# A change to a kernel

A Trainium2 kernel in raw Bass. Each change is traced through the code before it is run; then its result is given, and at the end why.

## The inputs

From the reference program:

~~~python
kernel_name = 'mk_prb_d1_jaxref_r8_9d3cb8'
~~~

The reference program's inputs, by name, type and shape:

~~~text
L0_attn_x: float32 [2, 512, 256]
L0_attn_w_y: float32 [256, 256]
L0_attn_b_y: float32 [256]
L0_attn_w_x: float32 [256, 256]
L0_attn_b_x: float32 [256]
L0_attn_conv_w: float32 [4, 256]
L0_attn_conv_b: float32 [256]
L0_attn_a_param: float32 [256]
L0_attn_w_ig: float32 [256, 256]
L0_attn_b_ig: float32 [256]
L0_attn_w_ag: float32 [256, 256]
L0_attn_b_ag: float32 [256]
L0_attn_w_out: float32 [256, 256]
L0_attn_b_out: float32 [256]
L0_ffn_w1: float32 [682, 256]
L0_ffn_w3: float32 [682, 256]
L0_ffn_w2: float32 [256, 682]
~~~

## The kernel

This version passes the check below. Parts that the changes do not touch are left out, as marked.

~~~python
from contextlib import ExitStack
import concourse.bass as bass
from concourse import mybir
P = 128
SEQS, SEQ = 2, 512
TOKENS = SEQS * SEQ
D = 256
HIDDEN = 682
TAPS = 4
KC = D // P
TILES = SEQ // P
FULL = HIDDEN // P
TAIL = HIDDEN - FULL * P
HALF = 64
W3_AT = FULL * P + HALF
W13 = W3_AT + HIDDEN
EPS = 1e-5
WARM = 12
WEIGHTS = D * HIDDEN
B_Y, B_X, CONV_B, A_PARAM, B_IG, B_AG, CONV_W = (KC * i for i in range(7))
PARAMS = CONV_W + KC * TAPS
WX, WY, WIG, WAG, WOUT = range(5)
def build(nc: bass.Bass, x, dense, w13t, w2t, params, b_out, out):
    f32, f32r, bf16 = mybir.dt.float32, mybir.dt.float32r, mybir.dt.bfloat16
    ALU, ACT = mybir.AluOpType, mybir.ActivationFunctionType
    x_dram = x.rearrange("(s t p) d -> s p t d", s=SEQS, p=P)
    out_dram = out.rearrange("(s t p) d -> s p t d", s=SEQS, p=P)
    ctx = ExitStack()
    with ctx:
        def sb(name, shape, dt=f32):
            return ctx.enter_context(nc.sbuf_tensor(name, shape, dt))
        def sem(name):
            return ctx.enter_context(nc.semaphore(name))
        x_sb = sb("x_sb", [P, SEQS, TILES, D])
# ... lines 35 to 39 left out
        w_raw = sb("w_raw", [P, 5, KC, D])
        w_hi = sb("w_hi", [P, 5, KC, D], f32r)
        w_lo = sb("w_lo", [P, 5, KC, D], f32r)
# ... lines 43 to 47 left out
        mult = sb("mult", [P, SEQS, KC, SEQ])
# ... lines 49 to 52 left out
        ta = sb("ta", [P, SEQS, KC, SEQ])
# ... lines 54 to 56 left out
        gt = sb("gt", [P, SEQS, SEQ], f32r)
        gt_hi = sb("gt_hi", [P, SEQS, SEQ], f32r)
        RING = 3
# ... lines 60 to 74 left out
        gelu_in = sb("gelu_in", [P, 2])
        abs_sum = sb("abs_sum", [P, 4])
        thr = sb("thr", [P, 2, 2])
        scale = sb("scale", [P, 3])
        thr2 = sb("thr2", [P, 2])
        quarter = sb("quarter", [P, 1])
        s32 = sb("s32", [P, 1])
        w_flat = w_raw[:, :, :, :].rearrange("p m c n -> p (m c n)")
        silu = w_flat[:, 0:RING * SEQ].rearrange("p (r n) -> p r n", r=RING)
        silu_t = below[:, :, :].rearrange("p c n -> p (c n)").bitcast(f32)[:, 0:TOKENS]
        w13_flat = w13_raw[:, :, :].rearrange("p c n -> p (c n)")
        g = w13_flat[:, 0:RING * SEQ].rearrange("p (r n) -> p r n", r=RING)
        g_t = w13_flat[:, RING * SEQ:RING * SEQ + TOKENS]
        slot = [ctx.enter_context(nc.psum_tensor(f"slot{i}", [P, 2, SEQ], f32)) for i in range(4)]
        T_SLOT, X_SLOT, Y_SLOT = (0, 1), (2, 0), (3, 1)
        GX_SLOT, GA_SLOT = (2, 3), (0, 1)
        H_SLOT = ((2, 0, 1, 2, 0), (1, 2, 0, 1, 2))
        TAIL_SLOT = 3
        O_TILES = ((range(0, 2), range(2, 4)), (range(0, 2), range(2, 3), range(3, 4)))
        O_BANK = ((slot[3][:, 0], slot[3][:, 1]), (slot[0][:, 0], slot[0][:, 1], slot[1][:, 0]))
        S_BANK = (slot[1][:, 1], slot[2][:, 0], slot[2][:, 1])
        def state(s, c):
            return S_BANK[(KC * s + c) % len(S_BANK)]
        O_ALL = [(s, i) for s in range(SEQS) for i in range(len(O_TILES[s]))]
        sums13 = slot[3][:, 0, 0:2]
        sum2 = slot[2][:, 0, 0:2]
        WARM_SLOT = 3
        halves = (slice(0, SEQ // 2), slice(SEQ // 2, SEQ))
        def xt_bank(s, h):
            return slot[T_SLOT[s]][:, h].rearrange("p (c n) -> p c n", c=KC)
        x_loaded = [sem(f"x_loaded{i}") for i in range(TILES + 2)]
        w_loaded = [sem(f"w_loaded{m}") for m in range(5)]
        w1_loaded, w3_loaded = sem("w1_loaded"), sem("w3_loaded")
        w2_loaded = sem("w2_loaded")
        par_loaded, b_out_loaded = sem("par_loaded"), sem("b_out_loaded")
        gt_pads_set = sem("gt_pads_set")
        b_hi_set, b_split_set, b_placed = sem("b_hi_set"), sem("b_split_set"), sem("b_placed")
        out_stored = sem("out_stored")
        ones_set = sem("ones_set")
        consts_set, ident_set = sem("consts_set"), sem("ident_set")
# ... lines 115 to 122 left out
        wout_hi_set, wout_lo_set = sem("wout_hi_set"), sem("wout_lo_set")
        g_hi_end_set = sem("g_hi_end_set")
        sp_abs, sp_exp, sp_log, rate_set, half_b_set = (
            sem("sp_abs"), sem("sp_exp"), sem("sp_log"), sem("rate_set"), sem("half_b_set"))
        abs13_set, abs2_set, sum13_psum, sum2_psum = (
            sem("abs13_set"), sem("abs2_set"), sem("sum13_psum"), sem("sum2_psum"))
        thr_set, scale2_set, s2_ready = sem("thr_set"), sem("scale2_set"), sem("s2_ready")
        below_set, w13_q_set, w2_q_set = sem("below_set"), sem("w13_q_set"), sem("w2_q_set")
        xb_psum = sem("xb_psum")
        tap_set, tap_step, conv_set = sem("tap_set"), sem("tap_step"), sem("conv_set")
        conv_hi_set, conv_lo_set = sem("conv_hi_set"), sem("conv_lo_set")
        y_psum, y_set = sem("y_psum"), sem("y_set")
        gx_psum, ga_psum, tx_set, ta_set = sem("gx_psum"), sem("ga_psum"), sem("tx_set"), sem("ta_set")
        a_set, a2_set, mult_set, mult0_set = sem("a_set"), sem("a2_set"), sem("mult_set"), sem("mult0_set")
        nx_step, nx_set, nx1_set = sem("nx_step"), sem("nx_set"), sem("nx1_set")
        a_psum, h_set, hy_set = sem("a_psum"), sem("h_set"), sem("hy_set")
        h_psum, silu_set, g_set, g_hi_set, g_lo_set = (
            sem("h_psum"), sem("silu_set"), sem("g_set"), sem("g_hi_set"), sem("g_lo_set"))
        t_psum, silu_t_set, g_t_set, gt_hi_set, gt_lo_set = (
            sem("t_psum"), sem("silu_t_set"), sem("g_t_set"), sem("gt_hi_set"), sem("gt_lo_set"))
        hy_hi_set, hy_lo_set = sem("hy_hi_set"), sem("hy_lo_set")
        o_psum, o_set = sem("o_psum"), sem("o_set")
        ON_ACT = 2 * FULL - 2
        HJ = [(s, j) for s in range(SEQS) for j in range(FULL)]
        def store(queue, n):
            s, i = O_ALL[n]
            queue.wait_ge(o_set, n + 1)
            t = slice(O_TILES[s][i].start, O_TILES[s][i].stop)
            queue.dma_start(out_dram[s][:, t], x_sb[:, s, t]).then_inc(out_stored, 16)
        block = ctx.enter_context(nc.Block())
        @block.sync
        def _(sp):
            def square(m):
                sp.dma_start(w_raw[:, m], dense[m].rearrange("(c p) n -> p c n", p=P)).then_inc(w_loaded[m], 16)
            for t in range(TILES):
                sp.dma_start(x_sb[:, 0, t], x_dram[0][:, t]).then_inc(x_loaded[t], 16)
            square(WX)
            for i in range(2):
                t = slice(i * TILES // 2, (i + 1) * TILES // 2)
                sp.dma_start(x_sb[:, 1, t], x_dram[1][:, t]).then_inc(x_loaded[TILES + i], 16)
            square(WY)
            square(WIG)
            square(WAG)
            w13_dram = w13t.rearrange("(c p) n -> p c n", p=P)
            sp.dma_start(w13_raw[:, :, 0:HIDDEN], w13_dram[:, :, 0:HIDDEN]).then_inc(w1_loaded, 16)
            sp.dma_start(w13_raw[:, :, W3_AT:W13], w13_dram[:, :, HIDDEN:2 * HIDDEN]).then_inc(w3_loaded, 16)
            sp.dma_start(w2_raw[:, 0:FULL], w2t[0:FULL * P].rearrange("(j p) n -> p j n", p=P)).then_inc(w2_loaded, 16)
            sp.wait_ge(gaps_set, 2)
            sp.dma_start(w2_raw[0:TAIL, FULL], w2t[FULL * P:HIDDEN]).then_inc(w2_loaded, 16)
            sp.dma_start(w2_raw[HALF:HALF + TAIL, FULL], w2t[FULL * P:HIDDEN]).then_inc(w2_loaded, 16)
            square(WOUT)
            sp.dma_start(b_row[:, :], b_out.rearrange("(o d) -> o d", o=1)).then_inc(b_out_loaded, 16)
            sp.wait_ge(w2_q_set, 1)
            sp.wait_ge(b_split_set, 1)
            for k in range(2):
                sp.dma_start(w2_q[TAIL + k:TAIL + k + 1, FULL].bitcast(f32), b_split[:, k].bitcast(f32)).then_inc(b_placed, 16)
            for n in (0, 1, 2, 4):
                store(sp, n)
            sp.wait_ge(out_stored, 16 * len(O_ALL))
        @block.gpsimd
        def _(pool):
            nc.gpsimd.memset(ones[:, :], 1.0).then_inc(ones_set, 1)
            nc.gpsimd.memset(ident[:, :], 0.0).then_inc(consts_set, 1)
            nc.gpsimd.memset(w13_raw[:, :, HIDDEN:W3_AT], 0.0).then_inc(gaps_set, 1)
            nc.gpsimd.memset(w2_raw[:, FULL, :], 0.0).then_inc(gaps_set, 1)
            pool.wait_ge(consts_set, 1)
            nc.gpsimd.affine_select(out=ident[:, :], in_=ident[:, :], compare_op=ALU.not_equal, fill=1.0, base=0,
                                    pattern=[[-1, P]], channel_multiplier=1).then_inc(ident_set, 1)
            nc.gpsimd.memset(power[:, :], -0.5).then_inc(power_set, 1)
            nc.gpsimd.memset(abs_sum[:, 3:4], 0.0).then_inc(consts_set, 1)
            pool.wait_ge(gaps_set, 2)
            pool.wait_ge(ident_set, 1)
            pool.wait_ge(power_set, 1)
            pool.wait_ge(consts_set, 2)
            nc.gpsimd.memset(gt[32:HALF].bitcast(f32), 1.0).then_inc(gt_pads_set, 1)
            pool.wait_ge(gt_pads_set, 1)
            def square_hi(m):
                pool.wait_ge(w_loaded[m], 16)
                nc.gpsimd.tensor_copy(w_hi[:, m], w_raw[:, m]).then_inc(w_hi_set, 1)
            def square_lo(m, chunks=range(KC)):
                pool.wait_ge(w_hi_set, m + 1)
                c = slice(chunks.start, chunks.stop)
                nc.gpsimd.tensor_tensor(w_lo[:, m, c], w_raw[:, m, c], w_hi[:, m, c].bitcast(f32), ALU.subtract).then_inc(w_lo_set, len(chunks))
            def rates():
                pool.wait_ge(sp_log, 1)
                nc.gpsimd.tensor_scalar(sp_e[:, 0], par[:, A_PARAM:A_PARAM + KC], 0.0, None, ALU.max).then_inc(rate_set, 1)
                pool.wait_ge(rate_set, 1)
                nc.gpsimd.tensor_tensor(sp_e[:, 1], sp_e[:, 0], sp_e[:, 2], ALU.add).then_inc(rate_set, 1)
                pool.wait_ge(rate_set, 2)
                nc.gpsimd.tensor_scalar(a_rate[:, :], sp_e[:, 1], -4.0, None, ALU.mult).then_inc(rate_set, 1)
            def rstd_of(s, tiles, ready):
                pool.wait_ge(mv_set, TILES * s + tiles.stop)
                nc.gpsimd.tensor_scalar(v_eps[:, s, tiles], mv[:, s, tiles, 1], EPS, None, ALU.add).then_inc(v_set, 1)
                pool.wait_ge(v_set, ready)
                pool.wait_ge(power_set, 1)
                nc.gpsimd.tensor_tensor(rstd[:, s, tiles], v_eps[:, s, tiles], power[:, tiles], ALU.pow).then_inc(rstd_set, 1)
            def tap_biases():
                pool.wait_ge(par_loaded, 16)
                for k in range(TAPS):
                    nc.gpsimd.tensor_tensor(b_tap[:, k], par[:, CONV_W + KC * k:CONV_W + KC * (k + 1)], par[:, B_X:B_X + KC], ALU.mult).then_inc(b_tap_set, 1)
            def tap_sum(i):
                pool.wait_ge(b_tap_set, TAPS)
                if i:
                    pool.wait_ge(conv_c_set, i)
                sum_so_far = conv_c[:, i - 1] if i else par[:, CONV_B:CONV_B + KC]
                nc.gpsimd.tensor_tensor(conv_c[:, i], sum_so_far, b_tap[:, TAPS - 1 - i], ALU.add).then_inc(conv_c_set, 1)
            def half_biases():
                nc.gpsimd.tensor_scalar(half_b[:, :], par[:, B_IG:B_IG + 2 * KC], 0.5, None, ALU.mult).then_inc(half_b_set, 1)
            def lo_of_conv(s, c):
                pool.wait_ge(conv_hi_set, KC * s + c + 1)
                nc.gpsimd.tensor_tensor(conv_lo[:, s, c], conv[:, s, c], conv_hi[:, s, c].bitcast(f32), ALU.subtract).then_inc(conv_lo_set, 1)
            def lo_of_g(n):
                s, j = HJ[n]
                if n < ON_ACT:
                    pool.wait_ge(g_hi_set, n + 1)
                else:
                    pool.wait_ge(g_hi_end_set, n - ON_ACT + 1)
                nc.gpsimd.tensor_tensor(g_lo[:, j, s], g[:, n % RING], g_hi[:, j, s].bitcast(f32), ALU.subtract).then_inc(g_lo_set, 1)
            tap_biases()
            tap_sum(0)
            rstd_of(0, slice(0, TILES // 2), 1)
            rstd_of(0, slice(TILES // 2, TILES), 2)
            for i in range(1, TAPS):
                tap_sum(i)
            pool.wait_ge(xn_set, TILES)
            square_lo(WX)
            square_lo(WY, range(0, 1))
            rstd_of(1, slice(0, TILES // 2), 3)
            rstd_of(1, slice(TILES // 2, TILES), 4)
            pool.wait_ge(xn_set, 2 * TILES)
            square_lo(WY, range(1, KC))
            for m in (WIG, WAG):
                square_hi(m)
                square_lo(m)
            lo_of_conv(0, 0)
            pool.wait_ge(conv_lo_set, 1)
            nc.gpsimd.memset(gt[96:P].bitcast(f32), 0.0).then_inc(gt_pads_set, 1)
            pool.wait_ge(gt_pads_set, 2)
            lo_of_conv(0, 1)
            pool.wait_ge(wout_hi_set, 1)
            nc.gpsimd.tensor_tensor(w_lo[:, WOUT], w_raw[:, WOUT], w_hi[:, WOUT].bitcast(f32), ALU.subtract).then_inc(wout_lo_set, 1)
            half_biases()
            rates()
            lo_of_conv(1, 0)
            pool.wait_ge(b_hi_set, 1)
            nc.gpsimd.tensor_tensor(b_split[:, 1], b_row[:, :], b_split[:, 0].bitcast(f32), ALU.subtract).then_inc(b_split_set, 1)
            lo_of_conv(1, 1)
            for n in range(2 * FULL):
                lo_of_g(n)
            def gated_products(c):
                pool.wait_ge(mult0_set, 1)
                pool.wait_ge(nx_step, SEQS)
                pool.wait_ge(mult_set, KC + c + 1)
                nc.gpsimd.tensor_tensor(tx[:, 1, c], tx[:, 1, c], mult[:, 1, c], ALU.mult).then_inc(nx1_set, 1)
            for c in range(KC):
                gated_products(c)
            for s in range(SEQS):
                for c in range(KC):
                    pool.wait_ge(hy_hi_set, KC * s + c + 1)
                    nc.gpsimd.tensor_tensor(hy_lo[:, s, c], tx[:, s, c], hy_hi[:, s, c].bitcast(f32), ALU.subtract).then_inc(hy_lo_set, 1)
        @block.scalar
        def _(act):
            act.dma_start(par[:, :], params).then_inc(par_loaded, 16)
            def square_hi(m):
                act.wait_ge(w_loaded[m], 16)
                nc.scalar.activation(w_hi[:, m], w_raw[:, m], ACT.Copy).then_inc(w_hi_set, 1)
            def xt_hi_of(s):
                for h in range(2):
                    act.wait_ge(xt_psum, 2 * s + h + 1)
                    nc.scalar.activation(xt_hi[:, s, :, halves[h]], xt_bank(s, h), ACT.Copy).then_inc(xt_hi_set, 1)
            junk_a = tx[:, :, :, :].rearrange("p s c n -> p (s c n)")
            junk_b = ta[:, :, :, :].rearrange("p s c n -> p (s c n)")
            junk_c = g_hi[:, :, :, :].rearrange("p j s n -> p (j s n)")
            def abs_sum_of(src, chunks, junk, col, done):
                parts, n = src.shape[0], src.shape[-1]
                out = junk[0:parts, 0:chunks * n]
                if chunks > 1:
                    out = out.rearrange("p (c n) -> p c n", c=chunks)
                nc.scalar.activation(out, src, ACT.Abs, accum_out=abs_sum[0:parts, col:col + 1]).then_inc(done, 1)
# ... lines 302 to 308 left out
            def newest_tap(s):
                act.wait_ge(conv_c_set, TAPS)
                act.wait_ge(xb_psum, s + 1)
                k = TAPS - 1
                for c in range(KC):
                    nc.scalar.activation(conv[:, s, c, k:], slot[X_SLOT[s]][:, c, k:], ACT.Identity,
                                         scale=par[:, CONV_W + KC * k + c:CONV_W + KC * k + c + 1],
                                         bias=conv_c[:, k, c:c + 1]).then_inc(tap_set, 1)
            def gelu_of(s):
                act.wait_ge(y_psum, s + 1)
                for c in range(KC):
                    nc.scalar.activation(y[:, s, c], slot[Y_SLOT[s]][:, c], ACT.Gelu,
                                         bias=par[:, B_Y + c:B_Y + c + 1]).then_inc(y_set, 1)
            def silu_of(n):
                s, j = HJ[n]
                act.wait_ge(h_psum, n + 1)
                if n >= RING:
                    act.wait_ge(g_set, n - RING + 1)
                nc.scalar.activation(silu[:, n % RING], slot[H_SLOT[s][j]][:, 0], ACT.Silu,
                                     scale=scale[:, 0:1]).then_inc(silu_set, 1)
            def g_hi_of(n):
                s, j = HJ[n]
                act.wait_ge(g_set, n + 1)
                nc.scalar.activation(g_hi[:, j, s], g[:, n % RING], ACT.Copy).then_inc(g_hi_set, 1)
            def tail_hi(dst):
                act.wait_ge(g_t_set, 1)
                act.wait_ge(gt_pads_set, 2)
                nc.scalar.activation(dst.rearrange("p s n -> p (s n)"), g_t[HALF:HALF + TAIL], ACT.Copy).then_inc(gt_hi_set, 1)
            def conv_hi_of(s, c):
                act.wait_ge(conv_set, KC * s + c + 1)
                nc.scalar.activation(conv_hi[:, s, c], conv[:, s, c], ACT.Copy).then_inc(conv_hi_set, 1)
            def gate_x(s):
                act.wait_ge(half_b_set, 1)
                act.wait_ge(gx_psum, s + 1)
                for c in range(KC):
                    nc.scalar.activation(tx[:, s, c], slot[GX_SLOT[s]][:, c], ACT.Tanh,
                                         scale=0.5, bias=half_b[:, c:c + 1]).then_inc(tx_set, 1)
            def gate_a(s):
                act.wait_ge(ga_psum, s + 1)
                for c in range(KC):
                    nc.scalar.activation(ta[:, s, c], slot[GA_SLOT[s]][:, c], ACT.Tanh,
                                         scale=0.5, bias=half_b[:, KC + c:KC + c + 1]).then_inc(ta_set, 1)
            def decays(s):
                act.wait_ge(rate_set, 3)
                for c in range(KC):
                    act.wait_ge(ta_set, KC * s + c + 1)
                    nc.scalar.activation(ta[:, s, c], ta[:, s, c], ACT.Exp, scale=a_rate[:, c:c + 1],
                                         bias=a_rate[:, c:c + 1]).then_inc(a_set, 1)
            def mult_of(s, c):
                act.wait_ge(quarter_set, 1)
                act.wait_ge(a2_set, s + 1)
                if s == 0:
                    act.wait_ge(mult0_set, c + 2)
                dst = mult[:, 1, c] if s else state(0, c)
                nc.scalar.activation(dst[:, 1:], mult[:, s, c, 1:], ACT.Sqrt, scale=-0.25, bias=quarter[:, 0:1]).then_inc(mult_set, 1)
            def hy_hi_of(s, c):
                act.wait_ge(hy_set, KC * s + c + 1)
                act.wait_ge(ga_psum, s + 1)
                nc.scalar.activation(hy_hi[:, s, c], tx[:, s, c], ACT.Copy).then_inc(hy_hi_set, 1)
            square_hi(WX)
            xt_hi_of(0)
            square_hi(WY)
            act.wait_ge(quarter_set, 2)
            nc.scalar.activation(gelu_in[:, 1:2], gelu_in[:, 0:1], ACT.Gelu)
            newest_tap(0)
            xt_hi_of(1)
            act.wait_ge(w1_loaded, 16)
            abs_sum_of(w13_raw[:, :, 0:HIDDEN], KC, junk_a, 0, abs13_set)
            act.wait_ge(w3_loaded, 16)
            abs_sum_of(w13_raw[:, :, W3_AT:W13], KC, junk_b, 1, abs13_set)
            conv_hi_of(0, 0)
            act.wait_ge(w_loaded[WOUT], 16)
            nc.scalar.activation(w_hi[:, WOUT], w_raw[:, WOUT], ACT.Copy).then_inc(wout_hi_set, 1)
            newest_tap(1)
            conv_hi_of(0, 1)
            gelu_of(0)
            act.wait_ge(b_out_loaded, 16)
            nc.scalar.activation(b_split[:, 0], b_row[:, :], ACT.Copy).then_inc(b_hi_set, 1)
            conv_hi_of(1, 0)
            gelu_of(1)
# ... lines 389 to 400 left out
            silu_of(0)
            silu_of(1)
            act.wait_ge(t_psum, 1)
            act.wait_ge(w2_q_set, 1)
            nc.scalar.activation(silu_t[HALF:HALF + TAIL], slot[TAIL_SLOT][0:TAIL].rearrange("p s n -> p (s n)"), ACT.Silu,
                                 scale=scale[0:TAIL, 0:1]).then_inc(silu_t_set, 1)
            g_hi_of(0)
            for n in range(2, 2 * FULL):
                silu_of(n)
                if n <= ON_ACT:
                    g_hi_of(n - 1)
                if n == FULL - 1:
                    tail_hi(gt_hi[HALF:HALF + TAIL])
                if n == FULL + 2:
                    tail_hi(gt[0:TAIL])
            for s in range(SEQS):
                for c in range(KC):
                    mult_of(s, c)
            act.wait_ge(g_hi_end_set, 2)
            nc.scalar.activation(state(1, 0), ta[:, 1, 0], ACT.Copy).then_inc(a_psum, 1)
            hy_hi_of(0, 0)
            nc.scalar.activation(state(1, 1), ta[:, 1, 1], ACT.Copy).then_inc(a_psum, 1)
            hy_hi_of(0, 1)
            hy_hi_of(1, 0)
            hy_hi_of(1, 1)
            store(act, 3)
        @block.vector
        def _(dve):
            nc.vector.memset(quarter[:, :], 0.25).then_inc(quarter_set, 1)
            nc.vector.memset(mult[:, 1, :, 0:1], 0.5).then_inc(mult0_set, 1)
            nc.vector.memset(gelu_in[:, 0:1], 0.0).then_inc(quarter_set, 1)
            def statistics(s, tiles):
                for t in tiles:
                    nc.vector.bn_stats(stats[:, s, t], x_sb[:, s, t]).then_inc(stats_set, 1)
            def variance(s, tiles):
                for t in tiles:
                    dve.wait_ge(stats_set, TILES * s + t + 1)
                    nc.vector.bn_aggr(mv[:, s, t], stats[:, s, t]).then_inc(mv_set, 1)
            def normalise(s, tiles, ready):
                dve.wait_ge(rstd_set, ready)
                for t in tiles:
                    nc.vector.tensor_scalar(xn[:, s, t], x_sb[:, s, t], mv[:, s, t, 0:1], rstd[:, s, t:t + 1],
                                            ALU.subtract, ALU.mult).then_inc(xn_set, 1)
            def xt_lo_of(s, parts=range(2)):
                for h in parts:
                    dve.wait_ge(xt_hi_set, 2 * s + h + 1)
                    nc.vector.tensor_tensor(xt_lo[:, s, :, halves[h]], xt_bank(s, h), xt_hi[:, s, :, halves[h]].bitcast(f32), ALU.subtract).then_inc(xt_lo_set, 1)
            def threshold_13():
                dve.wait_ge(sum13_psum, 1)
                nc.vector.tensor_scalar(thr[:, 0], sums13, 0.5 / WEIGHTS, None, ALU.mult).then_inc(thr_set, 1)
                nc.vector.tensor_scalar(thr[:, 1], sums13, -0.5 / WEIGHTS, None, ALU.mult).then_inc(thr_set, 1)
                nc.vector.tensor_scalar(scale[:, 0:2], sums13, 1.0 / WEIGHTS, None, ALU.mult).then_inc(thr_set, 1)
            def ternary_13():
                dve.wait_ge(thr_set, 2)
                dve.wait_ge(gaps_set, 1)
                parts = (slice(0, W3_AT), slice(W3_AT, W13))
                for i, cols in enumerate(parts):
                    nc.vector.tensor_scalar(below[:, :, cols], w13_raw[:, :, cols], thr[:, 1, i:i + 1], None, ALU.is_lt).then_inc(below_set, 1)
                for i, cols in enumerate(parts):
                    dve.wait_ge(below_set, i + 1)
                    nc.vector.scalar_tensor_tensor(out=w13_q[:, :, cols], in0=w13_raw[:, :, cols], scalar=thr[:, 0, i:i + 1],
                                                   in1=below[:, :, cols], op0=ALU.is_gt, op1=ALU.subtract).then_inc(w13_q_set, 1)
            def threshold_2():
                dve.wait_ge(sum2_psum, 1)
                nc.vector.tensor_scalar(scale[:, 2:3], sum2[:, 0:1], sum2[:, 1:2], 1.0 / WEIGHTS, ALU.add, ALU.mult).then_inc(s2_ready, 1)
                nc.vector.tensor_scalar(thr2[:, 0:1], sum2[:, 0:1], sum2[:, 1:2], 0.5 / WEIGHTS, ALU.add, ALU.mult).then_inc(s2_ready, 1)
                nc.vector.tensor_scalar(thr2[:, 1:2], sum2[:, 0:1], sum2[:, 1:2], -0.5 / WEIGHTS, ALU.add, ALU.mult).then_inc(s2_ready, 1)
                dve.wait_ge(s2_ready, 1)
                dve.wait_ge(thr_set, 3)
                nc.vector.tensor_tensor(s32[:, :], scale[:, 1:2], scale[:, 2:3], ALU.mult).then_inc(scale2_set, 1)
            def first_columns(s, c):
                dve.wait_ge(conv_c_set, TAPS)
                dve.wait_ge(tap_set, KC * s + c + 1)
                k = TAPS - 1
                nc.vector.scalar_tensor_tensor(
                    out=conv[:, s, c, 0:k], in0=slot[X_SLOT[s]][:, c, 0:k],
                    scalar=par[:, CONV_W + KC * k + c:CONV_W + KC * k + c + 1],
                    in1=conv_c[:, 0:k, c], op0=ALU.mult, op1=ALU.add).then_inc(tap_step, 1)
            def older_taps(s, c):
                step = (TAPS - 1) * (KC * s + c)
                for i in range(1, TAPS):
                    k = TAPS - 1 - i
                    dve.wait_ge(tap_step, step + i)
                    nc.vector.scalar_tensor_tensor(
                        out=conv[:, s, c, i:], in0=slot[X_SLOT[s]][:, c, 0:SEQ - i],
                        scalar=par[:, CONV_W + KC * k + c:CONV_W + KC * k + c + 1],
                        in1=conv[:, s, c, i:], op0=ALU.mult, op1=ALU.add).then_inc(conv_set if i == TAPS - 1 else tap_step, 1)
            def ternary_w2():
                dve.wait_ge(s2_ready, 3)
                dve.wait_ge(w13_q_set, 2)
                b2 = below[:, :, :].rearrange("p c n -> p (c n)")[:, 0:(FULL + 1) * D].rearrange("p (j d) -> p j d", d=D)
                nc.vector.tensor_scalar(b2, w2_raw[:, :, :], thr2[:, 1:2], None, ALU.is_lt).then_inc(below_set, 1)
                dve.wait_ge(below_set, 3)
                nc.vector.scalar_tensor_tensor(out=w2_q[:, :, :], in0=w2_raw[:, :, :], scalar=thr2[:, 0:1], in1=b2,
                                               op0=ALU.is_gt, op1=ALU.subtract).then_inc(w2_q_set, 1)
            def g_of(n):
                s, j = HJ[n]
                if n == 0:
                    dve.wait_ge(scale2_set, 1)
                dve.wait_ge(silu_set, n + 1)
                if n >= RING:
                    dve.wait_ge(g_lo_set, n - RING + 1)
                nc.vector.scalar_tensor_tensor(out=g[:, n % RING], in0=silu[:, n % RING], scalar=s32[:, 0:1],
                                               in1=slot[H_SLOT[s][j]][:, 1], op0=ALU.mult, op1=ALU.mult).then_inc(g_set, 1)
            def g_hi_end(n):
                s, j = HJ[n]
                nc.vector.scalar_tensor_tensor(out=g_hi[:, j, s], in0=silu[:, n % RING], scalar=s32[:, 0:1],
                                               in1=slot[H_SLOT[s][j]][:, 1], op0=ALU.mult, op1=ALU.mult).then_inc(g_hi_end_set, 1)
            def gated_input(s):
                dve.wait_ge(tx_set, KC * (s + 1))
                nc.vector.scalar_tensor_tensor(out=tx[:, s], in0=tx[:, s], scalar=1.0, in1=conv[:, s],
                                               op0=ALU.add, op1=ALU.mult).then_inc(nx_step, 1)
            def squares(s):
                dve.wait_ge(a_set, KC * (s + 1))
                nc.vector.tensor_tensor(mult[:, s, :, 1:], ta[:, s, :, 1:], ta[:, s, :, 1:], ALU.mult).then_inc(a2_set, 1)
            def first_root(s, c):
                nc.vector.memset(state(s, c)[:, 0:1], 0.5).then_inc(mult0_set, 1)
            def gated_products(c):
                dve.wait_ge(nx_step, 1)
                dve.wait_ge(mult_set, c + 1)
                nc.vector.tensor_tensor(state(0, c), tx[:, 0, c], state(0, c), ALU.mult).then_inc(nx_set, 1)
            def scan(s, c):
                if s == 0:
                    dve.wait_ge(nx_set, c + 1)
                    a, nx = ta[:, 0, c], state(0, c)
                else:
                    dve.wait_ge(nx1_set, c + 1)
                    dve.wait_ge(a_psum, c + 1)
                    a, nx = state(1, c), tx[:, 1, c]
                nc.vector.tensor_tensor_scan(state(s, c), a, nx, 0.0, ALU.mult, ALU.add).then_inc(h_set, 1)
            def gated_output(s, c):
                dve.wait_ge(y_set, KC * s + c + 1)
                dve.wait_ge(h_set, KC * s + c + 1)
                nc.vector.tensor_tensor(tx[:, s, c], state(s, c), y[:, s, c], ALU.mult).then_inc(hy_set, 1)
            def output(n):
                s, i = O_ALL[n]
                dve.wait_ge(o_psum, n + 1)
                t = slice(O_TILES[s][i].start, O_TILES[s][i].stop)
                nc.vector.tensor_tensor(x_sb[:, s, t], O_BANK[s][i][:, 0:len(O_TILES[s][i]) * D].rearrange("p (t d) -> p t d", d=D),
                                        x_sb[:, s, t], ALU.add).then_inc(o_set, 1)
            def tail_product():
                dve.wait_ge(silu_t_set, 1)
                nc.vector.scalar_tensor_tensor(out=g_t[HALF:HALF + TAIL], in0=silu_t[HALF:HALF + TAIL], scalar=s32[HALF:HALF + TAIL, 0:1],
                                               in1=slot[TAIL_SLOT][HALF:HALF + TAIL].rearrange("p s n -> p (s n)"),
                                               op0=ALU.mult, op1=ALU.mult).then_inc(g_t_set, 1)
            def tail_lo():
                dve.wait_ge(gt_hi_set, 1)
                nc.vector.tensor_tensor(gt[HALF:HALF + TAIL].rearrange("p s n -> p (s n)"), g_t[HALF:HALF + TAIL],
                                        gt_hi[HALF:HALF + TAIL].rearrange("p s n -> p (s n)").bitcast(f32), ALU.subtract).then_inc(gt_lo_set, 1)
            tile_halves = (range(0, TILES // 2), range(TILES // 2, TILES))
            for i in range(2):
                for t in tile_halves[i]:
                    dve.wait_ge(x_loaded[t], 16)
                    statistics(0, [t])
                variance(0, tile_halves[i])
            for i in range(2):
                normalise(0, tile_halves[i], i + 1)
            xt_lo_of(0, [0])
            dve.wait_ge(x_loaded[TILES], 16)
            statistics(1, [0])
            xt_lo_of(0, [1])
            statistics(1, [1])
            variance(1, tile_halves[0])
            dve.wait_ge(x_loaded[TILES + 1], 16)
            statistics(1, tile_halves[1])
            variance(1, tile_halves[1])
            normalise(1, tile_halves[0], 3)
            first_columns(0, 0)
            normalise(1, tile_halves[1], 4)
            older_taps(0, 0)
            xt_lo_of(1)
            first_columns(0, 1)
            older_taps(0, 1)
            for c in range(KC):
                first_columns(1, c)
                older_taps(1, c)
            threshold_13()
            ternary_13()
            threshold_2()
            gated_input(0)
            gated_input(1)
            ternary_w2()
            squares(0)
            squares(1)
            g_of(0)
            g_of(1)
            tail_product()
            for n in range(2, ON_ACT):
                g_of(n)
                if n == FULL:
                    tail_lo()
            for n in range(ON_ACT, 2 * FULL):
                g_of(n)
                g_hi_end(n)
                dve.wait_ge(g_hi_end_set, n - ON_ACT + 1)
                first_root(0, n - ON_ACT)
            for s in range(SEQS):
                for c in range(KC):
                    if s == 0:
                        gated_products(c)
                    scan(s, c)
                    gated_output(s, c)
            for n in range(len(O_ALL)):
                output(n)
        @block.tensor
        def _(pe):
            def transposes(s, tiles):
                for t in tiles:
                    pe.wait_ge(xn_set, TILES * s + t + 1)
                    for c in range(KC):
                        mm = nc.tensor.transpose(xt_bank(s, 2 * t // TILES)[:, c, t * P % (SEQ // 2):t * P % (SEQ // 2) + P],
                                                 xn[:, s, t, c * P:(c + 1) * P], ident[:, :])
                    if 2 * (t + 1) % TILES == 0:
                        mm.then_inc(xt_psum, 1)
            def dense_terms(dst, m, terms, first, last, chunk_ready=None, chunks=range(KC)):
                for c in chunks:
                    if chunk_ready:
                        pe.wait_ge(chunk_ready[0], chunk_ready[1] + c)
                    for o in range(KC):
                        for i, (w, v) in enumerate(terms):
                            mm = nc.tensor.matmul(dst[:, o], w[:, m, c, o * P:(o + 1) * P], v[:, c], start=(first and i == 0 and c == 0),
                                                  stop=(last and i == len(terms) - 1 and c == KC - 1))
                return mm
            def dense_product(dst, m, hi, lo, done, hi_ready=None, lo_ready=None, between=None):
                dense_terms(dst, m, [(w_hi, hi), (w_lo, hi)], True, False, hi_ready)
                if between:
                    between()
                dense_terms(dst, m, [(w_hi, lo)], False, True, lo_ready).then_inc(done, 1)
            def hidden(n):
                s, j = HJ[n]
                for o, col in enumerate((j * P, W3_AT + TAIL + j * P)):
                    for c in range(KC):
                        for v in (xt_hi, xt_lo):
                            mm = nc.tensor.matmul(slot[H_SLOT[s][j]][:, o], w13_q[:, c, col:col + P], v[:, s, c],
                                                  start=(c == 0 and v is xt_hi), stop=(c == KC - 1 and v is xt_lo))
                mm.then_inc(h_psum, 1)
            def hidden_tail():
                for s in range(SEQS):
                    for c in range(KC):
                        for v in (xt_hi, xt_lo):
                            mm = nc.tensor.matmul(slot[TAIL_SLOT][:, s], w13_q[:, c, FULL * P:(FULL + 1) * P], v[:, s, c],
                                                  start=(c == 0 and v is xt_hi), stop=(c == KC - 1 and v is xt_lo))
                mm.then_inc(t_psum, 1)
            def out_tile(s, i, t):
                at = (t - O_TILES[s][i].start) * D
                return O_BANK[s][i][:, at:at + D]
            def down(s):
                for j in range(FULL + 1):
                    if j < FULL:
                        pe.wait_ge(g_lo_set, FULL * s + j + 1)
                    else:
                        pe.wait_ge(gt_hi_set, 2)
                        pe.wait_ge(gt_lo_set, 1)
                        pe.wait_ge(b_placed, 32)
                    for i, tiles in enumerate(O_TILES[s]):
                        for t in tiles:
                            rows = slice(t * P, (t + 1) * P)
                            parts = (g_hi[:, j], g_lo[:, j]) if j < FULL else (gt,)
                            for k, v in enumerate(parts):
                                nc.tensor.matmul(out_tile(s, i, t), v[:, s, rows], w2_q[:, j], start=(j == 0 and t == tiles.start and k == 0),
                                                 stop=False, skip_group_check=True)
            def project(s, banks):
                for c in range(KC):
                    for k, (v, w, ready) in enumerate(((hy_hi, w_hi, hy_hi_set), (hy_hi, w_lo, hy_hi_set), (hy_lo, w_hi, hy_lo_set))):
                        pe.wait_ge(ready, KC * s + c + 1)
                        for i in banks:
                            for t in O_TILES[s][i]:
                                mm = nc.tensor.matmul(out_tile(s, i, t), v[:, s, c, t * P:(t + 1) * P], w[:, WOUT, c],
                                                      start=False, stop=(c == KC - 1 and k == 2), skip_group_check=True)
                            if c == KC - 1 and k == 2:
                                mm.then_inc(o_psum, 1)
            def warm(count, cols):
                for _ in range(count):
                    nc.tensor.matmul(slot[WARM_SLOT][:, 0, 0:cols], ones[:, :], ones[:, 0:cols], start=True, stop=True)
# ... lines 675 to 681 left out
            def sums_of_w13():
                pe.wait_ge(abs13_set, 2)
                pe.wait_ge(y_set, KC)
                nc.tensor.matmul(sums13, ones[:, :], abs_sum[:, 0:2], start=True, stop=True).then_inc(sum13_psum, 1)
            def sum_of_w2():
                pe.wait_ge(abs2_set, 2)
                pe.wait_ge(tx_set, KC)
                nc.tensor.matmul(sum2, ones[:, :], abs_sum[:, 2:4], start=True, stop=True).then_inc(sum2_psum, 1)
            def first_x_terms(weights, part, ready, h):
                pe.wait_ge(ready, h + 1)
                for c in range(KC):
                    for o in range(KC):
                        for w in weights:
                            mm = nc.tensor.matmul(slot[X_SLOT[0]][:, o, halves[h]], w[:, WX, c, o * P:(o + 1) * P],
                                                  part[:, 0, c, halves[h]],
                                                  start=(part is xt_hi and h == 0 and c == 0 and w is w_hi),
                                                  stop=(part is xt_lo and h == 1 and c == KC - 1), skip_group_check=True)
                return mm
# ... lines 700 to 704 left out
            for h in range(2):
                first_x_terms((w_lo,), xt_hi, xt_hi_set, h)
            first_x_terms((w_hi,), xt_lo, xt_lo_set, 1).then_inc(xb_psum, 1)
            pe.wait_ge(w_hi_set, WY + 1)
            dense_terms(slot[Y_SLOT[0]], WY, [(w_hi, xt_hi[:, 0])], True, False)
# ... lines 710 to 718 left out
            pe.wait_ge(xt_lo_set, 4)
            dense_terms(slot[X_SLOT[1]], WX, [(w_hi, xt_lo[:, 1])], False, True).then_inc(xb_psum, 1)
            dense_product(slot[Y_SLOT[1]], WY, xt_hi[:, 1], xt_lo[:, 1], y_psum)
            def gate_bank(s, m, slots, o):
                terms = [(w, v, c) for w, v in ((w_hi, conv_hi), (w_lo, conv_hi), (w_hi, conv_lo)) for c in range(KC)]
                for i, (w, v, c) in enumerate(terms):
                    mm = nc.tensor.matmul(slot[slots[s]][:, o], w[:, m, c, o * P:(o + 1) * P], v[:, s, c],
                                          start=(i == 0), stop=(i == len(terms) - 1))
                return mm
            def gate_product(s, m, slots, done, between=None):
                pe.wait_ge(w_lo_set, KC * (m + 1))
                dense_product(slot[slots[s]], m, conv_hi[:, s], conv_lo[:, s], done,
                              (conv_hi_set, KC * s + 1), (conv_lo_set, KC * s + 1), between)
# ... lines 732 to 740 left out
            gate_product(1, WIG, GX_SLOT, gx_psum, sum_of_w2)
            pe.wait_ge(y_set, 2 * KC)
            gate_product(1, WAG, GA_SLOT, ga_psum)
            pe.wait_ge(w13_q_set, 2)
            pe.wait_ge(s2_ready, 3)
            hidden(0)
            pe.wait_ge(ta_set, KC)
            hidden(1)
            pe.wait_ge(tx_set, 2 * KC)
            hidden_tail()
            pe.wait_ge(ta_set, 2 * KC)
            hidden(2)
            pe.wait_ge(g_set, 1)
            hidden(3)
            pe.wait_ge(g_set, 2)
            hidden(4)
            pe.wait_ge(g_set, 3)
            hidden(5)
            pe.wait_ge(g_set, 4)
            hidden(6)
            pe.wait_ge(g_set, 5)
            hidden(7)
            pe.wait_ge(g_set, 6)
            hidden(8)
            pe.wait_ge(g_set, 7)
            hidden(9)
            pe.wait_ge(w2_q_set, 1)
            pe.wait_ge(g_t_set, 1)
            down(0)
            pe.wait_ge(g_hi_end_set, 1)
            down(1)
            pe.wait_ge(wout_lo_set, 1)
            project(0, range(len(O_TILES[0])))
            for i in range(len(O_TILES[1])):
                project(1, [i])
def kernel(L0_attn_x, L0_attn_w_y, L0_attn_b_y, L0_attn_w_x, L0_attn_b_x, L0_attn_conv_w, L0_attn_conv_b,
           L0_attn_a_param, L0_attn_w_ig, L0_attn_b_ig, L0_attn_w_ag, L0_attn_b_ag, L0_attn_w_out, L0_attn_b_out,
           L0_ffn_w1, L0_ffn_w3, L0_ffn_w2):
    import numpy as np
    import concourse.bacc as bacc
    from concourse.bass_utils import run_bass_kernel_spmd
    x = np.ascontiguousarray(L0_attn_x)
# ... lines 783 to 794 left out
    aps = [nc.dram_tensor(k, v.shape, mybir.dt.from_np(v.dtype), kind="ExternalInput").ap() for k, v in arrays.items()]
    out = nc.dram_tensor("out", (TOKENS, D), mybir.dt.float32, kind="ExternalOutput").ap()
# ... lines 797 to 800 left out
~~~

## The check

Each version is built for the chip and then run in the instruction-level simulator with its race detector on. The run must end, and the outputs must be finite and agree with the reference within bounds. A version can fail by a data race, a semaphore race, a deadlock, NaN or inf, wrong values, a read of memory that it has not written, or a refusal by the build. The simulator fills memory that was never written with NaN and refuses most reads of bytes that still belong to an earlier tile.

## Change 1, to the kernel above

~~~diff
--- before.py
+++ after.py
@@ -84,7 +84,6 @@
         silu_t = below[:, :, :].rearrange("p c n -> p (c n)").bitcast(f32)[:, 0:TOKENS]
         w13_flat = w13_raw[:, :, :].rearrange("p c n -> p (c n)")
         g = w13_flat[:, 0:RING * SEQ].rearrange("p (r n) -> p r n", r=RING)
-        g_t = w13_flat[:, RING * SEQ:RING * SEQ + TOKENS]
         slot = [ctx.enter_context(nc.psum_tensor(f"slot{i}", [P, 2, SEQ], f32)) for i in range(4)]
         T_SLOT, X_SLOT, Y_SLOT = (0, 1), (2, 0), (3, 1)
         GX_SLOT, GA_SLOT = (2, 3), (0, 1)
@@ -99,6 +98,7 @@
         sums13 = slot[3][:, 0, 0:2]
         sum2 = slot[2][:, 0, 0:2]
         WARM_SLOT = 3
+        g_t = slot[TAIL_SLOT][:, :, :].rearrange("p s n -> p (s n)")
         halves = (slice(0, SEQ // 2), slice(SEQ // 2, SEQ))
         def xt_bank(s, h):
             return slot[T_SLOT[s]][:, h].rearrange("p (c n) -> p c n", c=KC)
@@ -133,7 +133,7 @@
         conv_hi_set, conv_lo_set = sem("conv_hi_set"), sem("conv_lo_set")
         y_psum, y_set = sem("y_psum"), sem("y_set")
         gx_psum, ga_psum, tx_set, ta_set = sem("gx_psum"), sem("ga_psum"), sem("tx_set"), sem("ta_set")
-        a_set, a2_set, mult_set, mult0_set = sem("a_set"), sem("a2_set"), sem("mult_set"), sem("mult0_set")
+        a_set, a2_set, a2_act_set, mult_set, mult0_set = sem("a_set"), sem("a2_set"), sem("a2_act_set"), sem("mult_set"), sem("mult0_set")
         nx_step, nx_set, nx1_set = sem("nx_step"), sem("nx_set"), sem("nx1_set")
         a_psum, h_set, hy_set = sem("a_psum"), sem("h_set"), sem("hy_set")
         h_psum, silu_set, g_set, g_hi_set, g_lo_set = (
@@ -142,7 +142,7 @@
             sem("t_psum"), sem("silu_t_set"), sem("g_t_set"), sem("gt_hi_set"), sem("gt_lo_set"))
         hy_hi_set, hy_lo_set = sem("hy_hi_set"), sem("hy_lo_set")
         o_psum, o_set = sem("o_psum"), sem("o_set")
-        ON_ACT = 2 * FULL - 2
+        ON_ACT = FULL + 1
         HJ = [(s, j) for s in range(SEQS) for j in range(FULL)]
         def store(queue, n):
             s, i = O_ALL[n]
@@ -154,8 +154,8 @@
         def _(sp):
             def square(m):
                 sp.dma_start(w_raw[:, m], dense[m].rearrange("(c p) n -> p c n", p=P)).then_inc(w_loaded[m], 16)
-            for t in range(TILES):
-                sp.dma_start(x_sb[:, 0, t], x_dram[0][:, t]).then_inc(x_loaded[t], 16)
+            for i, t in enumerate((slice(0, 1), slice(1, 2), slice(2, TILES))):
+                sp.dma_start(x_sb[:, 0, t], x_dram[0][:, t]).then_inc(x_loaded[i], 16)
             square(WX)
             for i in range(2):
                 t = slice(i * TILES // 2, (i + 1) * TILES // 2)
@@ -259,16 +259,18 @@
             nc.gpsimd.memset(gt[96:P].bitcast(f32), 0.0).then_inc(gt_pads_set, 1)
             pool.wait_ge(gt_pads_set, 2)
             lo_of_conv(0, 1)
-            pool.wait_ge(wout_hi_set, 1)
-            nc.gpsimd.tensor_tensor(w_lo[:, WOUT], w_raw[:, WOUT], w_hi[:, WOUT].bitcast(f32), ALU.subtract).then_inc(wout_lo_set, 1)
             half_biases()
+            lo_of_conv(1, 0)
             rates()
-            lo_of_conv(1, 0)
+            lo_of_conv(1, 1)
+            pool.wait_ge(nx_step, SEQS)
             pool.wait_ge(b_hi_set, 1)
             nc.gpsimd.tensor_tensor(b_split[:, 1], b_row[:, :], b_split[:, 0].bitcast(f32), ALU.subtract).then_inc(b_split_set, 1)
-            lo_of_conv(1, 1)
             for n in range(2 * FULL):
                 lo_of_g(n)
+                if n == 1:
+                    pool.wait_ge(wout_hi_set, 1)
+                    nc.gpsimd.tensor_tensor(w_lo[:, WOUT], w_raw[:, WOUT], w_hi[:, WOUT].bitcast(f32), ALU.subtract).then_inc(wout_lo_set, 1)
             def gated_products(c):
                 pool.wait_ge(mult0_set, 1)
                 pool.wait_ge(nx_step, SEQS)
@@ -324,6 +326,8 @@
                 act.wait_ge(h_psum, n + 1)
                 if n >= RING:
                     act.wait_ge(g_set, n - RING + 1)
+                if n >= RING + ON_ACT:
+                    act.wait_ge(g_hi_end_set, n - RING - ON_ACT + 1)
                 nc.scalar.activation(silu[:, n % RING], slot[H_SLOT[s][j]][:, 0], ACT.Silu,
                                      scale=scale[:, 0:1]).then_inc(silu_set, 1)
             def g_hi_of(n):
@@ -356,11 +360,17 @@
                                          bias=a_rate[:, c:c + 1]).then_inc(a_set, 1)
             def mult_of(s, c):
                 act.wait_ge(quarter_set, 1)
-                act.wait_ge(a2_set, s + 1)
+                if s == 0:
+                    act.wait_ge(a2_set, 1)
+                else:
+                    act.wait_ge(a2_act_set, c + 1)
                 if s == 0:
                     act.wait_ge(mult0_set, c + 2)
                 dst = mult[:, 1, c] if s else state(0, c)
                 nc.scalar.activation(dst[:, 1:], mult[:, s, c, 1:], ACT.Sqrt, scale=-0.25, bias=quarter[:, 0:1]).then_inc(mult_set, 1)
+            def square_of(c):
+                act.wait_ge(a_set, KC + c + 1)
+                nc.scalar.activation(mult[:, 1, c, 1:], ta[:, 1, c, 1:], ACT.Square).then_inc(a2_act_set, 1)
             def hy_hi_of(s, c):
                 act.wait_ge(hy_set, KC * s + c + 1)
                 act.wait_ge(ga_psum, s + 1)
@@ -411,12 +421,14 @@
                     g_hi_of(n - 1)
                 if n == FULL - 1:
                     tail_hi(gt_hi[HALF:HALF + TAIL])
-                if n == FULL + 2:
+                if n == FULL + 1:
                     tail_hi(gt[0:TAIL])
+                if n in (FULL + 2, FULL + 3):
+                    square_of(n - FULL - 2)
             for s in range(SEQS):
                 for c in range(KC):
                     mult_of(s, c)
-            act.wait_ge(g_hi_end_set, 2)
+            act.wait_ge(g_hi_end_set, 2 * FULL - ON_ACT)
             nc.scalar.activation(state(1, 0), ta[:, 1, 0], ACT.Copy).then_inc(a_psum, 1)
             hy_hi_of(0, 0)
             nc.scalar.activation(state(1, 1), ta[:, 1, 1], ACT.Copy).then_inc(a_psum, 1)
@@ -550,7 +562,7 @@
             tile_halves = (range(0, TILES // 2), range(TILES // 2, TILES))
             for i in range(2):
                 for t in tile_halves[i]:
-                    dve.wait_ge(x_loaded[t], 16)
+                    dve.wait_ge(x_loaded[min(t, 2)], 16)
                     statistics(0, [t])
                 variance(0, tile_halves[i])
             for i in range(2):
@@ -578,22 +590,21 @@
             ternary_13()
             threshold_2()
             gated_input(0)
-            gated_input(1)
             ternary_w2()
             squares(0)
-            squares(1)
             g_of(0)
             g_of(1)
+            gated_input(1)
             tail_product()
-            for n in range(2, ON_ACT):
+            for n in range(2, 2 * FULL):
                 g_of(n)
                 if n == FULL:
                     tail_lo()
-            for n in range(ON_ACT, 2 * FULL):
-                g_of(n)
-                g_hi_end(n)
-                dve.wait_ge(g_hi_end_set, n - ON_ACT + 1)
-                first_root(0, n - ON_ACT)
+                if n >= ON_ACT:
+                    g_hi_end(n)
+                if n >= 2 * FULL - KC:
+                    dve.wait_ge(g_hi_end_set, n - ON_ACT + 1)
+                    first_root(0, n - 2 * FULL + KC)
             for s in range(SEQS):
                 for c in range(KC):
                     if s == 0:
@@ -649,8 +660,6 @@
                     if j < FULL:
                         pe.wait_ge(g_lo_set, FULL * s + j + 1)
                     else:
-                        pe.wait_ge(gt_hi_set, 2)
-                        pe.wait_ge(gt_lo_set, 1)
                         pe.wait_ge(b_placed, 32)
                     for i, tiles in enumerate(O_TILES[s]):
                         for t in tiles:
@@ -750,24 +759,16 @@
             hidden_tail()
             pe.wait_ge(ta_set, 2 * KC)
             hidden(2)
-            pe.wait_ge(g_set, 1)
-            hidden(3)
-            pe.wait_ge(g_set, 2)
-            hidden(4)
-            pe.wait_ge(g_set, 3)
-            hidden(5)
-            pe.wait_ge(g_set, 4)
-            hidden(6)
-            pe.wait_ge(g_set, 5)
-            hidden(7)
-            pe.wait_ge(g_set, 6)
-            hidden(8)
-            pe.wait_ge(g_set, 7)
-            hidden(9)
+            for n in range(3, 2 * FULL):
+                pe.wait_ge(g_set, n - 2)
+                if n - 2 > ON_ACT:
+                    pe.wait_ge(g_hi_end_set, n - 2 - ON_ACT)
+                hidden(n)
             pe.wait_ge(w2_q_set, 1)
-            pe.wait_ge(g_t_set, 1)
+            pe.wait_ge(gt_hi_set, 2)
+            pe.wait_ge(gt_lo_set, 1)
             down(0)
-            pe.wait_ge(g_hi_end_set, 1)
+            pe.wait_ge(g_hi_end_set, 2 * FULL - 1 - ON_ACT)
             down(1)
             pe.wait_ge(wout_lo_set, 1)
             project(0, range(len(O_TILES[0])))
~~~

### Trace

1. Hunks in order.
 - `g_t` moves from `w13_flat` (SBUF) to `slot[TAIL_SLOT]`, which is slot 3 and both its banks.
 - A new semaphore `a2_act_set`. `ON_ACT` goes from 8 to 6 (FULL = 5).
 - The x load for sequence 0 becomes three DMAs on `x_loaded[0..2]`.
 - Pool: `wout_lo`, `rates` and `lo_of_conv` are reordered, with a new wait on `nx_step`.
 - ACT: a wait in `silu_of`; `mult_of` waits on `a2_act_set`; new `square_of`; the second `tail_hi` moves from n = 7 to n = 6; the final wait becomes 4.
 - DVE: `min(t, 2)`; `gated_input(1)` is moved, `squares(1)` removed, the g loop merged.
 - PE: the `gt` waits move ahead of `down(0)`; the hidden loop is rewritten; `down(1)` waits for 3.

2. x loads. The slices 0:1, 1:2, 2:4 increment `x_loaded[0]`, `[1]`, `[2]` by 16 each. DVE waits on indices 0, 1, 2, 2. Tile 3 arrives in the third DMA, whose full 16 is awaited. Sequence 1 keeps indices 4 and 5. Every read of sequence 0 is covered by `dve.wait_ge(x_loaded[min(t, 2)], 16)`.

3. `ON_ACT` = 6. ACT runs `g_hi_of(0)`, then `if n <= ON_ACT: g_hi_of(n - 1)` for n = 2..6, giving g_hi 1..5. DVE runs `g_hi_end` for n = 6..9, four increments. All ten g_hi blocks are written once. Pool's `lo_of_g(6)` waits for `g_hi_end_set` 1 and `lo_of_g(9)` for 4. `g_hi_end(n)` follows `g_of(n)` on DVE's FIFO, so its completion also places g.

4. Ring of `silu`: does `silu_of(9)` overwrite slot 0 while `g_hi_end(6)` reads it? n = 9 satisfies `n >= RING + ON_ACT`, and the wait is 9-3-6+1 = 1, met by `g_hi_end(6)`. `silu_of(8)` reuses slot 2 of n = 5, read only by `g_of(5)`, with wait `g_set` 6. For g, `g_of(9)` waits for `g_lo_set` 7, after `lo_of_g(6)`. Both rings hold.

5. Hidden slots. The order is 2,0,1,2,0,1,2,0,1,2, so hidden(n) reuses slot n-3. hidden(3) waits for `g_set` 1, hidden(6) for 4, hidden(9) for 7. Only n = 9 has n-2 > 6, and it waits for `g_hi_end_set` 1, the second reader of n = 6. That matches the constants removed, plus the needed extra wait.

6. Ends of the loop. `first_root(0,0)` runs at n = 8 after `g_hi_end_set` 3 and writes slot 1 bank 1; `first_root(0,1)` runs at n = 9 after 4 and writes slot 2 bank 0. `mult_of(0,c)` waits for `mult0_set` 2 and 3. ACT's copy to `state(1,0)`, slot 2 bank 1, waits for 4, after `g_hi_end(9)`. `down(1)` waits for 3: slot 0 was last used by n = 7 and slot 1 bank 0 by n = 8. The third increment is `g_hi_end(8)`, so the banks are free.

7. `square_of(c)` at n = 7, 8 waits for `a_set` 3, 4, then writes `mult[:, 1, c, 1:]` by ACT. Column 0 was set by DVE's memset and is disjoint. `mult_of(1,c)` waits for `a2_act_set` c+1, and Pool waits for `mult_set` 3, 4 plus `mult0_set` 1. DVE's remaining `squares(0)` gives `a2_set` 1, the only value now awaited. The decays that feed `a_set` are partly in left-out lines (389 to 400); the old DVE `squares(1)` needed the same values earlier, before `g_of(0)`.

8. Pool order and deadlock. `pool.wait_ge(nx_step, SEQS)` needs DVE's `gated_input(1)`, after `g_of(1)`. Does `g_of(0)` or `g_of(1)` need Pool's g_lo? Only `n >= RING` does. `gated_input(1)` needs `tx_set` 4, whose matmuls need `conv_lo(1,1)`, issued before this wait. `wout_lo` follows `lo_of_g(1)`; w_raw's WOUT starts at element 2048, above silu's 1536. `b_split` still reaches SP before `down` waits on `b_placed`. No cycle appears.

9. `g_t` in PSUM, writes. `tail_product` reads silu_t (SBUF) and slot 3 partitions 64..105, and writes fp32 back over the same elements. That is one PSUM input and a 4-byte write, both legal for VectorE. `hidden_tail` finished before, through `t_psum` and `silu_t_set`. `down(0)` overwrites slot 3 only after `gt_hi_set` 2 and `gt_lo_set` 1, which name all three readers. Both `down` passes also get their `gt` reads covered by these waits.

10. `g_t` in PSUM, the readers. ACT's first `tail_hi` runs at n = 4 and raises `gt_hi_set` to 1. DVE's `tail_lo` follows `g_of(5)` with only `dve.wait_ge(gt_hi_set, 1)`. ACT's second `tail_hi(gt[0:TAIL])` follows `g_hi_of(5)` at n = 6, and waits only for `g_t_set` 1 and `gt_pads_set` 2. Is there a wait between these two? None: `gt_lo_set` is awaited by PE alone, and `gt_hi_set` 2 also only by PE.

11. Timing of step 10. `g_of(5)` raises `g_set` to 6, releasing both `g_hi_of(5)` on ACT and, by queue order, `tail_lo` on DVE. `tail_lo` streams 1024 columns, about 1.1 µs at 0.96 GHz. `g_hi_of(5)` streams 512 columns, about 0.6 µs with its fixed cost if silu_of(6) has already run. Then ACT starts reading the same partitions 64..105 of slot 3. Overlap is likely, and nothing prevents it.

12. Does it matter that both are reads? The bytes do not race. The Trainium skill's PSUM page, however, says that ScalarE and VectorE on one bank and 32-partition quadrant collide, reads against reads included, with an error and mostly wrong data for the readers. Both accesses cover quadrants 2 and 3 of both banks of slot 3. Earlier, `g_t` sat in SBUF, where this overlap was harmless. The other printed ACT/DVE neighbours stay on separate banks or are ordered: `silu_of` uses bank 0 against `g_of` on bank 1, and `first_columns` follows `tap_set`.

13. Weighing. Slots, semaphore counts and operand legality all close. The one place left open is the unordered pair `tail_lo` (DVE) and the second `tail_hi` (ACT) on slot 3. By the chip's rule it is a bank conflict; whether the check's detector treats a read pair as such is the uncertainty, since no written byte is contested. The forecast is a reported PSUM bank conflict there, with a pass as the near alternative.

Verdict before the run: it fails with a data race (chance of passing: 45 in 100).

### Result

The version failed with a data race.

~~~text
PsumBankConflict: PSUM bank conflict (core 0): Activation READ(slot3) and the earlier DVE READ(slot3) both use PSUM bank 6, partitions 64-95, and nothing orders them: the earlier instruction is DVE instruction #71 and engine Activation is only synchronized with DVE instructions through #70.
Prior Instruction I-517 : DVE TensorTensor wait:S[gt_hi_set]>=1 out=[dt.float32r@gt_set+65536:[[1024, 42], [1, 1024]]] in=[dt.float32@slot3_set+65536:[[1024, 42], [1, 1024]], dt.float32@gt_hi_set+65536:[[1024, 42], [1, 1024]]] op=AluOpType.subtract  update:S[gt_lo_set]++1
Current Instruction I-331 : ACT Activation wait:S[gt_pads_set]>=2 out=[dt.float32r@gt_set:[[1024, 42], [1, 1024]]] in=[dt.float32@slot3_set+65536:[[1024, 42], [1, 1024]], 0, 1, 0] func=ActivationFunctionType.Copy  update:S[gt_hi_set]++1
~~~

## Trying a fix

Step 10 found this pair, and step 12 gave the rule. I-517 is `tail_lo` (DVE instruction #71), I-331 the second `tail_hi`; Activation knows DVE only through #70. The missing order is supplied by awaiting `gt_lo_set` 1 before I-331, leaving `g_t` in PSUM.

~~~diff
--- before.py
+++ after.py
@@ -423,4 +423,5 @@
                     tail_hi(gt_hi[HALF:HALF + TAIL])
                 if n == FULL + 1:
+                    act.wait_ge(gt_lo_set, 1)
                     tail_hi(gt[0:TAIL])
                 if n in (FULL + 2, FULL + 3):
~~~

`gt_lo_set` is raised only when `tail_lo` completes, so the two reads of slot 3 become ordered in every bank and quadrant. No cycle forms: `tail_lo` needs `g_of(5)` and `gt_hi_set` 1, and ACT has issued `silu_of(5)` and the first `tail_hi` before it waits. No count changes. The remaining risk is a second conflict that the first one hid, likely around the left-out lines or the moved squares; the printed orders make a pass much likelier. Chance of passing: 88 in 100.

The patched version passed the check.

The pass bears out the cause: with `tail_lo` ordered before the second `tail_hi`, nothing is reported. The patch cures the fault and gives up only the overlap of these two reads of slot 3, with ACT's queue held meanwhile. An alternative is to let `tail_lo` await `gt_hi_set` 2; no run tested that. The pass does not prove each hunk alone, and the patched version was not run on a chip.

## Why change 1 failed

The deciding rule comes from the Trainium skill's PSUM page: two engines on one bank and 32-partition quadrant collide, reads against reads included. In the kernel before the change `g_t` lay in `w13_flat`, in SBUF, where two readers do not collide.

On a chip the skill page reports an error status and mostly wrong data for colliding readers whenever the two overlap; not run here.

The trace in hindsight. Steps 10 and 12 decided it, and both hold. The result settles step 13's doubt whether "the check's detector treats a read pair as such": it does. Step 11's durations are estimates that the message does not test, and the detector's finding rests on missing order. Step 7 leaned on the left-out decays.

The message shows nothing about the other closed places; the patched version keeps the printed slot and ring waits and passed.

To carry over. When a buffer that two engines read moves from SBUF to PSUM, check that ScalarE and VectorE reads of the same bank and quadrant are ordered against each other, since on PSUM two reads collide too.
